# A change to a kernel

A Trainium2 kernel in raw Bass. Each change is traced through the code before it is run; then its result is given, and at the end why.

## The inputs

The reference program's inputs, by name, type and shape:

~~~text
L0_attn_x: float32 [4, 512, 256]
L0_attn_W_q: float32 [256, 256]
L0_attn_W_k: float32 [256, 256]
L0_attn_W_v: float32 [256, 256]
L0_attn_W_o: float32 [256, 256]
L0_ffn_Wr: float32 [256, 12]
L0_ffn_br: float32 [12]
L0_ffn_w1: float32 [12, 256, 640]
L0_ffn_b1: float32 [12, 640]
L0_ffn_w2: float32 [12, 640, 256]
L0_ffn_b2: float32 [12, 256]
L0_ffn_Wp1: float32 [256, 128]
L0_ffn_bp1: float32 [128]
L0_ffn_Wp2: float32 [128, 1]
L0_ffn_bp2: float32 [1]
L1_attn_kv_k: float32 [32, 128, 256]
L1_attn_kv_v: float32 [32, 128, 256]
L1_attn_Wq: float32 [256, 256]
L1_attn_Wo: float32 [256, 256]
L1_ffn_gate_w: float32 [8, 256]
L1_ffn_w_gate: float32 [8, 256, 176]
L1_ffn_w_up: float32 [8, 256, 176]
L1_ffn_w_down: float32 [8, 176, 256]
L1_ffn_shgate_w: float32 [256]
L1_ffn_shw_gate: float32 [256, 352]
L1_ffn_shw_up: float32 [256, 352]
L1_ffn_shw_down: float32 [352, 256]
~~~

## The kernel

This version passes the check below. Parts that the changes do not touch are left out, as marked.

~~~python
from contextlib import ExitStack
import concourse.bass as bass
from concourse import mybir
F32 = mybir.dt.float32
F32R = mybir.dt.float32r
BF16 = mybir.dt.bfloat16
F16 = mybir.dt.float16
U32 = mybir.dt.uint32
I32 = mybir.dt.int32
ACT = mybir.ActivationFunctionType
ALU = mybir.AluOpType
X = mybir.AxisListType.X
P = 128
D = 256
KD = D // P
NB = 4
S = 512
NT = NB * S // P
TB = S // P
EPS = 1e-5
E0, TOP0, I0 = 12, 3, 640
NI = I0 // P
PAIRS = TOP0 * NT
NBLK = (TOP0 * NB * S + E0 * (P - 1)) // P
HEADS, DH = 16, 16
KEYS = 4096
NKT = KEYS // P
HG = 4
NG = HEADS // HG
PARTS = 3
QP = 2
SIDE = 3
HALF = 64
ROWS = SIDE * DH + QP
Q_PART = [0, 0, 1]
K_PART = [0, 1, 0]
NP = HG // 2
# ... lines 38 to 44 left out
def build(nc, a, out):
    with ExitStack() as ctx:
        arrivals = ctx.enter_context(ExitStack())
        def sb(name, shape, dt=F32, stack=ctx, side=None):
            return stack.enter_context(nc.sbuf_tensor(name, shape, dt, side=side))
        def sem(name):
            return ctx.enter_context(nc.semaphore(name))
        ps = ctx.enter_context(nc.psum_tensor("banks", [P, 8, 512], F32))
        kparts = nc.dram_tensor("key_parts", [QP, D, KEYS], F32, kind="Internal").ap()
        qparts = nc.dram_tensor("query_parts", [QP, D, NB * S], F32, kind="Internal").ap()
        normed = nc.dram_tensor("normed_rows", [NB * S, D], F32, kind="Internal").ap()
        placed = nc.dram_tensor("expert_rows", [TOP0 * NB * S + NBLK * P, D], F32, kind="Internal").ap()
        x = sb("x", [P, NT, D])
        ident = sb("ident", [P, P])
        xn = sb("xn", [P, TB, D])
        xnT = sb("xnT", [P, KD, S])
        mhalf = sb("mhalf", [P, TB])
        acc = sb("acc", [P, NT, D])
# ... lines 63 to 65 left out
        ones = sb("ones", [P, P])
# ... lines 67 to 69 left out
        wqt = sb("wqt", [P, KD, D])
# ... lines 71 to 99 left out
            def wait(self):
                self.dve.wait_ge(step, self.n)
        def f32(t):
            return t.bitcast(F32)
# ... lines 104 to 107 left out
                self.meanvar = sb("meanvar" + tag, [P, TB, 2], F32, stack)
                self.vareps = sb("vareps" + tag, [P, TB], F32, stack)
                self.rstd = sb("rstd" + tag, [P, TB], F32, stack)
# ... lines 111 to 134 left out
        def norm_scalar(act, n, L):
            act.wait_ge(L.turned, n + 1)
            for k in range(KD):
                nc.scalar.copy(L.xnT[:, k, :], ps[:, L.bank + k, :]).then_inc(L.taken, 1)
# ... lines 139 to 147 left out
        main = Lane("", 0, xn, xnT, ctx, ctx)
# ... lines 149 to 182 left out
        with ExitStack() as l0:
# ... lines 184 to 206 left out
            def load_x(sp, h):
                tiles = slice(h * NT // 2, (h + 1) * NT // 2)
# ... lines 209 to 253 left out
            with ExitStack() as at:
# ... lines 255 to 279 left out
                with nc.Block() as block:
# ... lines 281 to 302 left out
                    def _(pe):
# ... lines 304 to 309 left out
                        def qkv(L, it):
                            B = L.bank
# ... lines 312 to 442 left out
                    def _(dve):
# ... lines 444 to 450 left out
                        def add_result(c, it):
                            L = lanes[c]
                            rows = rows_of(it, c)
# ... lines 454 to 871 left out
        with ExitStack() as l1:
            l1_used = []
            def l1_sems(names):
                made = [l1.enter_context(nc.semaphore(n)) for n in names.split()]
                l1_used.extend(made)
                return made
            kst = [sb(f"kst{i}", [P, NP, KEYS], F32R, l1) for i in range(2)]
            qst = [sb(f"qst{i}", [P, NP, S], F32R, l1) for i in range(NB)]
# ... lines 880 to 894 left out
            q_loaded = l1_sems(" ".join(f"q_loaded{i}" for i in range(NB)))
# ... lines 896 to 899 left out
            q_mm, q_taken, q_split, q_left, q_stored = l1_sems("q_mm q_taken q_split q_left q_stored")
            def load_ones(sp, i, done):
                for r in range(2):
                    row = r * HALF + SIDE * DH
                    sp.dma_start(f32(kst[i][row:row + QP]).rearrange("o h c -> o (h c)").rearrange("o (n c) -> o n c", c=P),
                                 ones[0:QP, :].unsqueeze(1).to_broadcast([QP, NP * KEYS // P, P])).then_inc(done, 16)
            def load_keys_in_turn(sp, i, g, done, before):
                n = before
                for r in range(2):
                    for s in range(SIDE):
                        sp.wait_ge(done, 16 * n)
                        src = kparts[K_PART[s]].rearrange("(q a r) c -> a r q c", a=2, r=DH)[r, :, g * NP:(g + 1) * NP, :]
                        sp.dma_start(f32(kst[i][r * HALF + s * DH:r * HALF + (s + 1) * DH]), src).then_inc(done, 16)
                        n += 1
                sp.wait_ge(done, 16 * n)
            def load_keys(sp, i, g, done, cols=slice(0, KEYS)):
                for r in range(2):
                    for s in range(SIDE):
                        src = kparts[K_PART[s]].rearrange("(q a r) c -> a r q c", a=2, r=DH)[r, :, g * NP:(g + 1) * NP, :]
                        sp.dma_start(f32(kst[i][r * HALF + s * DH:r * HALF + (s + 1) * DH, :, cols]), src[:, :, cols]).then_inc(done, 16)
            def load_values(sp, g, h):
# ... lines 921 to 927 stand in the diff
            def load_query_parts(sp, i, g):
                for r in range(2):
                    for s in range(SIDE):
                        src = qparts[Q_PART[s]].rearrange("(q a r) c -> a r q c", a=2, r=DH)[r, :, g * NP:(g + 1) * NP,
                                                                                            i * S:(i + 1) * S]
                        sp.dma_start(f32(qst[i][r * HALF + s * DH:r * HALF + (s + 1) * DH]), src).then_inc(q_loaded[i], 16)
            def load_zeros(sp, i):
                for r in range(2):
                    row = r * HALF + SIDE * DH
                    sp.dma_start(f32(qst[i][row:row + QP]).rearrange("o h s -> o (h s)").rearrange("o (n c) -> o n c", c=ZC),
                                 zeros[:].unsqueeze(1).to_broadcast([QP, NP * S // ZC, ZC])).then_inc(q_loaded[i], 16)
            def load_queries(sp, i, g):
                load_query_parts(sp, i, g)
                load_zeros(sp, i)
            def store_maxima(sp, H):
                sp.wait_ge(rows_ready, H + 1)
                sp.dma_start(maxima.rearrange("r s (n q j) -> q (r s n) j", q=4, j=32), mrows[:]).then_inc(rows_out, 16)
            def load_maxima(sp, H):
                sp.wait_ge(rows_out, 16 * (H + 1))
                B, h = divmod(H, NP)
                for r in range(2):
                    row = r * HALF + SIDE * DH
                    sp.dma_start(f32(qst[B % NB][row:row + QP, h, :]), maxima[r][:, h * S:(h + 1) * S]).then_inc(rows_in, 16)
            NU = TB * (KEYS // 512) * NP
            NH = NU // NP
            fold = maxp[:].rearrange("p r h t k -> p (r h t k)")[:, 0:2 * VR]
            def max_unit(u, i, keys, base):
                qt, kb, hp = u // 16, (u % 16) // 2, u % 2
                for r in range(2):
                    rows = slice(r * HALF, r * HALF + ROWS)
# ... lines 958 to 968 left out
            def max_total(H):
                return nc.vector.tensor_reduce(new_maxima(H), maxp[:, :, H % NP], X, ALU.max, negate=True)
# ... lines 971 to 973 left out
            def max_low(dve, H):
                dve.wait_ge(high_done, H + 1)
                nc.vector.tensor_tensor(new_parts(H, 1), new_maxima(H), f32(new_parts(H, 0)), ALU.subtract).then_inc(low_done, 1)
            def max_turned(dve, H):
                dve.wait_ge(low_done, H + 1)
# ... lines 979 to 984 stand in the diff
                rows_flat = TOP0 * TB * D
                spare_keys = f32(kst[1][:].rearrange("p h c -> p (h c)"))
                spare_probs = pring[:].rearrange("p n c -> p (n c)")
# ... lines 988 to 1016 stand in the diff
                    if k == KD - 1:
                        mm.then_inc(q_mm, 1)
                def take_queries(act, b):
                    for m in range(KD):
                        act.wait_ge(q_mm, KD * b + m + 1)
                        if m == 0:
                            act.wait_ge(q_stored, 16 * KD * b)
                        nc.scalar.copy(qsp[:, 0, m], ps[:, 2 + m, :]).then_inc(q_split, 1)
                        if b >= 2:
                            act.wait_ge(q_left, KD * (b - 1) + m + 1)
                        nc.scalar.copy(qf[:, m, :], ps[:, 2 + m, :]).then_inc(q_taken, 1)
                def leave(pool, b, m):
# ... lines 1029 to 1034 stand in the diff
                    sp.dma_start(qparts[:, m * P:(m + 1) * P, b * S:(b + 1) * S].rearrange("s p c -> p s c"),
                                 f32(qsp[:, :, m, :])).then_inc(q_stored, 16)
                with nc.Block() as block:
                    @block.sync
                    def _(sp):
# ... lines 1040 to 1042 left out
                        sp.wait_ge(zeros_set, 1)
                        load_zeros(sp, 0)
                        load_ones(sp, 0, keys_in0)
# ... lines 1046 to 1072 stand in the diff
                        for s in range(YO):
                            pool.wait_ge(y_out[s], 16 * len(range(s, NBLK, YO)))
                        nc.gpsimd.memset(zeros[:], 0.0).then_inc(zeros_set, 1)
                        nc.gpsimd.memset(pairs2[:], 1.0)
# ... lines 1077 to 1100 stand in the diff
                            return mm
                        def hidden_factor(n, c0, c1, bank):
                            pe.wait_ge(pooled_done, n + 1)
                            for m in range(KD):
                                mm = nc.tensor.matmul(ps[:, bank, 8:8 + c1 - c0], wp1[:, m, :], pooled[:, m, c0:c1],
                                                      start=(m == 0), stop=(m == KD - 1))
                            mm.then_inc(phi_mm, 1)
# ... lines 1108 to 1115 stand in the diff
                        norm_tensor(pe, 0, main)
                        pe.wait_ge(main.taken, KD)
                        for m in range(KD):
                            for k in range(KD):
                                query_piece(m, k)
                        for i in range(TB):
                            mm = pool_tokens(1, i, 6)
                        mm.then_inc(pooled_mm, 1)
# ... lines 1124 to 1131 stand in the diff
                                    turn_tile(pe, b, i, main)
# ... lines 1133 to 1145 stand in the diff
                                pe.wait_ge(phi_done, 2)
                            if u == TB * FEW // 512:
                                pe.wait_ge(keys_in1, 16 * 2 * SIDE)
                            max_unit(first_unit(u), 0, kst[0], 4 + 2 * (u % 2)).then_inc(max_mm, 1)
# ... lines 1150 to 1156 stand in the diff
                                    mm.then_inc(pooled_mm, 1)
                            if u == FAC_HIDDEN:
                                hidden_factor(2, 2, NB, POOLED_BANK)
                            if u == FAC_SUMMED:
                                summed_factor(2, 2, NB, POOLED_BANK)
                    @block.scalar
                    def _(act):
                        def exp_of(n, c0, c1):
                            act.wait_ge(phi_done, n + 1)
                            nc.scalar.activation(ephi[:, c0:c1], phi[:, c0:c1], ACT.Exp, scale=-1.0).then_inc(ephi_done, 1)
                        for s in block0_used:
                            act.sem_clear(s)
                        exp_of(0, 0, 1)
# ... lines 1170 to 1189 stand in the diff
                                                        ).then_inc(erows_done, 1)
                        def factor_step(i, n, c0, c1, bank):
                            g = slice(c0, c1)
                            if i == 0:
                                dve.wait_ge(pooled_mm, n + 1)
                                nc.vector.tensor_scalar(pooled[:, :, g], ps[:, bank:bank + KD, g], 1.0 / S, None, ALU.mult).then_inc(pooled_done, 1)
                            elif i == 1:
                                dve.wait_ge(phi_mm, 2 * n + 1)
                                ch(nc.vector.tensor_scalar(hp[:, g], ps[:, bank, 8:8 + c1 - c0], bp1[:, 0:1], 0.0, ALU.add, ALU.max))
                            elif i == 2:
                                ch.wait()
                                nc.vector.tensor_scalar(gp[:, g], hp[:, g], wp2[:, 0:1], None, ALU.mult).then_inc(gp_done, 1)
                            elif i == 3:
                                dve.wait_ge(phi_mm, 2 * n + 2)
                                nc.vector.tensor_scalar(phi[:, g], ps[:, bank, 16:16 + c1 - c0], bp2[:, 0:1], None, ALU.add).then_inc(phi_done, 1)
                            elif i == 4:
                                dve.wait_ge(ephi_done, n + 1)
# ... lines 1207 to 1213 left out
                            else:
                                ch.wait()
                                nc.vector.tensor_scalar(fac[:, g], fac[:, g], 1.0, None, ALU.add).then_inc(fac_done, 1)
# ... lines 1217 to 1219 left out
                        def residual(b, n):
                            tiles = slice(TB * b, TB * (b + 1))
                            dve.wait_ge(fac_done, n + 1)
                            ch(nc.vector.scalar_tensor_tensor(out=x[:, tiles, :], in0=acc[:, tiles, :], scalar=fac[:, b:b + 1],
                                                              in1=x[:, tiles, :], op0=ALU.mult, op1=ALU.add))
                            ch.wait()
                        def stats_of(b):
                            tiles = slice(TB * b, TB * (b + 1))
                            for t in range(TB):
                                nc.vector.bn_stats(main.stats[:, t, :], x[:, TB * b + t, :]).then_inc(main.stats_done, 1)
                            dve.wait_ge(main.stats_done, TB * (b + 1))
                            for t in range(TB):
                                nc.vector.bn_aggr(meanvar[:, TB * b + t, :], main.stats[:, t, :]).then_inc(main.aggr_done, 1)
# ... lines 1233 to 1238 stand in the diff
                        dve.wait_ge(main.rstd_done, 1)
                        for t in range(TB):
                            nc.vector.tensor_scalar(xn[:, t, :], x[:, t, :], meanvar[:, t, 0:1], rstd[:, t:t + 1],
                                                    ALU.subtract, ALU.mult).then_inc(main.norm_done, 1)
                        add_rows(1)
                        for m in range(KD):
                            dve.wait_ge(q_mm, m + 1)
                            nc.vector.tensor_copy(qsp[:, 0, m], ps[:, 2 + m, :]).then_inc(q_split, 1)
                            dve.wait_ge(q_split, m + 1)
                            nc.vector.tensor_tensor(qsp[:, 1, m], ps[:, 2 + m, :], f32(qsp[:, 0, m]), ALU.subtract).then_inc(q_left, 1)
                        factors(1, 1, 2, 6)
                        residual(1, 1)
                        stats_of(1)
                        for u in range(NH):
                            if u in ADD:
# ... lines 1254 to 1262 stand in the diff
                        dve.wait_ge(parts_set, 1)
                        max_total(0).then_inc(max_done, 1)
                        max_high(dve, 0)
                        max_low(dve, 0)
                        max_turned(dve, 0)
                        steps[0] = ch.n
                held0.close()
            wgu = sb("wgu", [P, KD, E1, 2, H1], F32, arrivals, "right")
# ... lines 1271 to 1276 stand in the diff
            STAGES = NP * BATCHES
            NM = NKT // 2
            def schedule():
                plan = [[] for _ in range(STAGES * NM)]
                for H in range(STAGES - 1):
                    begin, end = H * NM - (AHEAD if H else 0), (H + 1) * NM - AHEAD
# ... lines 1283 to 1288 stand in the diff
                return plan
            EARLY = 6
            plan = schedule()
            first = [("max", 1, u) for u in range(EARLY)]
            tail = [("turn_out", STAGES - 1, 0), ("turn_back", STAGES - 1, 0)]
            stage_in, score_mm, exp_done, value_mm, sums_taken, unit_mm, unit_taken, sums_in, rec_done, recs_out, spread_in, out_done, packed, late_in, odd_in, added, fold_made = \
                l1_sems("stage_in score_mm exp_done value_mm sums_taken unit_mm unit_taken sums_in rec_done recs_out spread_in "
# ... lines 1296 to 1303 left out
            def wait_unit(eng, n):
                eng.wait_ge(unit_taken, n + 1)
# ... lines 1306 to 1319 left out
            def pack(sp, H):
                B, h = divmod(H, NP)
                g, i = divmod(B, NB)
                sp.wait_ge(out_done, H + 1)
                for j in range(2):
                    row = (g % 2) * HG * DH + (2 * h + j) * DH
                    sp.dma_start(aT[row:row + DH, i, g // 2, :], osb[VR * j:VR * j + DH, :]).then_inc(packed, 16)
            def load_key_part(sp, n, g):
                r, s = divmod(n, SIDE)
                src = kparts[K_PART[s]].rearrange("(q a r) c -> a r q c", a=2, r=DH)[r, :, g * NP:(g + 1) * NP, :]
                sp.dma_start(f32(kst[g % 2][r * HALF + s * DH:r * HALF + (s + 1) * DH]), src).then_inc(stage_in, 16)
            def halves(G):
                ev = plan[G]
                return ev[:(len(ev) + 1) // 2], ev[(len(ev) + 1) // 2:]
            with nc.Block() as block:
                @block.sync
                def _(sp):
                    for H in range(STAGES):
                        B, h = divmod(H, NP)
# ... lines 1339 to 1353 stand in the diff
                                sp.dma_start(wgate[:], a["gateT"].rearrange("(k p) e -> p k e", p=P)).then_inc(gate_in, 16)
                                for k in range(KD):
                                    for f, w in enumerate(("wg", "wu")):
                                        sp.dma_start(wgu[:, k, :, f, :], a[w][k * P:(k + 1) * P, 0:E1 * H1].rearrange("p (e h) -> p e h", e=E1)
# ... lines 1358 to 1362 left out
                        if g + 1 < NG:
                            if H - NP * NB * g < 2 * SIDE:
                                load_key_part(sp, H - NP * NB * g, g + 1)
                            if h == 0:
                                if g and i == 0:
                                    sp.wait_ge(value_mm, NKT * B)
# ... lines 1369 to 1372 left out
                        if H + 1 < STAGES:
                            store_maxima(sp, H + 1)
                            load_maxima(sp, H + 1)
                            sp.wait_ge(rows_in, 16 * 2 * (H + 2))
                        if g + 1 < NG and i < NB - 1 and h == 1:
                            sp.wait_ge(score_mm, NKT * HG * (B + 1))
                            load_queries(sp, i, g + 1)
                    for b in range(2, NB - 1):
                        store_rows(sp, b, NB)
                    sp.wait_ge(rows1_out, 16 * (NB - 1))
# ... lines 1383 to 1389 stand in the diff
                            norm_pool(pool, NB + 1, main)
                        pool.wait_ge(added, H + 1)
                        pool.wait_ge(spread_in, 16 * 2 * (H + 1))
                        nc.gpsimd.tensor_tensor(osb[0:2 * VR], osb[0:2 * VR], bc[:], ALU.mult).then_inc(out_done, 1)
                        if H == STAGES - 3:
                            norm_pool(pool, NB, main)
                    norm_pool(pool, NB + 2, main)
                @block.tensor
                def _(pe):
                    units = 0
                    def scores(H, m, j):
                        B, h = divmod(H, NP)
# ... lines 1402 to 1411 left out
                        rows = slice((j % 2) * HALF, (j % 2) * HALF + ROWS)
                        nc.tensor.matmul(ps[:, score_bank(n), :], kst[g % 2][rows, h, kt * P:(kt + 1) * P], qst[i][rows, h, :],
                                         start=True, stop=True).then_inc(score_mm, 1)
                    def values(G, half):
                        H, m = divmod(G, NM)
                        B, h = divmod(H, NP)
# ... lines 1418 to 1431 left out
                    def front_products(pe, b, n, bank):
                        if n in (2, 4):
                            wait_unit(pe, units - 1)
                        if n in (0, 1):
                            if n == 0:
                                pe.wait_ge(packed, 16 * HG * (BATCHES - NB + b + 1))
# ... lines 1438 to 1441 left out
                        elif n in (2, 3):
                            pe.wait_ge(main.norm_done, TB * (NB + b + 1))
                            for t in range(TB):
                                mm = nc.tensor.transpose(ps[:, bank, t * P:(t + 1) * P], xn[:, t, (n - 2) * P:(n - 1) * P], ident[:])
                        else:
                            pe.wait_ge(gate_in, 16)
# ... lines 1448 to 1453 stand in the diff
                        if units >= 2:
                            wait_unit(pe, units - 2)
                        if units >= LAST_UNIT:
                            wait_unit(pe, units - 1)
                        if kind == "max":
# ... lines 1459 to 1468 stand in the diff
                            pe.wait_ge(sums_taken, i + 1)
                            pe.wait_ge(fold_made, 1)
                            for t in range(TB):
                                mm = nc.tensor.matmul(ps[:, base, t * 2 * VR:(t + 1) * 2 * VR], osb[:, t * P:(t + 1) * P], fold,
                                                      start=True, stop=True)
                        else:
                            for t in range(TB):
                                mm = nc.tensor.transpose(ps[:, base, t * P:(t + 1) * P], outT[:, t * P:(t + 1) * P], ident[:])
# ... lines 1477 to 1510 left out
                def _(act):
                    for G in range(STAGES * NM):
# ... lines 1513 to 1518 left out
                        for j in range(HG):
# ... lines 1520 to 1523 left out
                            nc.scalar.activation(pring[:, n % (2 * HG), :], ps[:, score_bank(n), :], ACT.Exp,
                                                 scale=float(DH) ** -0.5).then_inc(exp_done, 1)
                    act.wait_ge(value_mm, NM * STAGES)
# ... lines 1527 to 1529 left out
                def _(dve):
                    ch = Chain(dve, steps[0])
                    units = 0
                    def unit(kind, i, u):
                        nonlocal units
                        base = unit_bank(units)
                        dve.wait_ge(unit_mm, units + 1)
                        if kind == "max":
                            max_reduce(NP * u + i % NP, i, base).then_inc(unit_taken, 1)
                            if u == NH - 1:
                                wait_unit(dve, units)
                                max_total(i).then_inc(max_done, 1)
# ... lines 1542 to 1547 stand in the diff
                            view = ps[:, base, 0:TB * 2 * VR].rearrange("p (t h c) -> p t h c", t=TB, h=2)
                            ch(nc.vector.reciprocal(orec[:], view[:, :, :, DH]))
                            ch.wait()
                            dst = outT[:].rearrange("p (t q h d) -> p t q h d", t=TB, q=2, h=HG)[:, :, (NG - 1) % 2, HG - 2:HG]
                            for t in range(TB):
                                w = nc.vector.tensor_tensor(dst[:, t], view[:, t, :, 0:DH],
                                                            orec[:, t, :].unsqueeze(2).to_broadcast([P, 2, DH]), ALU.mult)
                            w.then_inc(unit_taken, 1)
                        else:
# ... lines 1557 to 1562 stand in the diff
                    def front_results(b, n, bank):
                        rows = lambda t: x[:, TB * b + t, :]
                        if n in (2, 3):
                            nc.vector.tensor_copy(xT1[b][:, n % 2, :], ps[:, bank, :]).then_inc(unit_taken, 1)
                        elif n in (0, 1):
                            t = TB * b + 2 * n
                            nc.vector.tensor_tensor(x[:, t:t + 2, :].rearrange("p t d -> p (t d)"),
                                                    x[:, t:t + 2, :].rearrange("p t d -> p (t d)"), ps[:, bank, :],
                                                    ALU.add).then_inc(unit_taken, 1)
                            if n == 1:
                                wait_unit(dve, units)
                                norm_stats(dve, NB + b, rows, main)
                                dve.wait_ge(main.rstd_done, NB + b + 1)
                                if b:
                                    dve.wait_ge(rows1_out, 16 * b)
                                for t in range(TB):
                                    nc.vector.tensor_scalar(xn[:, t, :], rows(t), main.meanvar[:, t, 0:1], main.rstd[:, t:t + 1],
                                                            ALU.subtract, ALU.mult).then_inc(main.norm_done, 1)
# ... lines 1581 to 1596 left out
        with ExitStack() as l3:
# ... lines 1598 to 1667 left out
            with nc.Block() as block:
                @block.sync
                def _(sp):
# ... lines 1671 to 1676 left out
                    for b in range(NB):
                        for k in range(TOP1):
                            r0 = k * NB * S + b * S
# ... lines 1680 to 2075 left out
~~~

## The check

Each version is built for the chip and then run in the instruction-level simulator with its race detector on. The run must end, and the outputs must be finite and agree with the reference within bounds. A version can fail by a data race, a semaphore race, a deadlock, NaN or inf, wrong values, a read of memory that it has not written, or a refusal by the build. The simulator fills memory that was never written with NaN and refuses most reads of bytes that still belong to an earlier tile. The race detector takes semaphore waits and drains, with what follows from them, as order. Queue order serves between TensorE's matmuls and transposes, except in the row-tile case below; on another engine it does not order a compute instruction's write after an earlier compute instruction's read, whatever the distance. It also counts as data races, when nothing orders them, two engines on one PSUM bank and 32-partition quadrant, reads included; two matmuls from different row tiles of one tiling mode into one bank and quadrant; and two Pool instructions in which different Q7 cores both read or both write the same 16 partitions, the cores being counted from each operand's start partition. A wait on an engine's compute instruction covers its earlier compute instructions. Most reads of SBUF or PSUM bytes last written under another tensor's name are refused, padding included.

## Change 1, to the kernel above

~~~diff
--- before.py
+++ after.py
@@ -921,7 +921,7 @@
                 c = (g * HG + h) * DH
                 sp.dma_start(vcur[g % 2][:, :, h, 0:DH], a["v"].rearrange("(t p) d -> p t d", p=P)[:, :, c:c + DH]
                              ).then_inc(v_loaded[g % 2], 16)
-            ZC = 64
+            ZC = 32
             zeros = sb("zeros", [QP, ZC], F32, l1)
             zeros_set, = l1_sems("zeros_set")
             Q_DMAS = 2 * (SIDE + 1)
@@ -979,6 +979,22 @@
                 if H:
                     dve.wait_ge(rows_out, 16 * H)
                 nc.vector.transpose(mrows[:], f32(mparts[:]).rearrange("p r s n -> p (r s n)")).then_inc(rows_ready, 1)
+            meanvar = sb("meanvar4", [P, NT, 2], F32, l1)
+            vareps = sb("vareps4", [P, NT], F32, l1)
+            rstd = vareps
+            def pow_of(pool, b):
+                tiles = slice(TB * b, TB * (b + 1))
+                pool.wait_ge(main.var_done, b + 1)
+                nc.gpsimd.tensor_tensor(rstd[:, tiles], vareps[:, tiles], mhalf[:], ALU.pow).then_inc(main.rstd_done, 1)
+            def apply_of(pool, b):
+                pool.wait_ge(main.rstd_done, b + 1)
+                if b == 1:
+                    pool.wait_ge(main.turned, 1)
+                elif b == 3:
+                    pool.wait_ge(q_split, KD * 2 + 1)
+                for t in range(TB * b, TB * (b + 1)):
+                    nc.gpsimd.tensor_scalar(xn[:, t - TB * b, :], x[:, t, :], meanvar[:, t, 0:1], rstd[:, t:t + 1],
+                                            ALU.subtract, ALU.mult).then_inc(main.norm_done, 1)
             with ExitStack() as qs:
                 qf = sb("qf", [P, KD, S], F32, qs)
                 qsp = sb("qsp", [P, QP, KD, S], F32R, qs)
@@ -988,29 +1004,27 @@
                 last_rows = sb("last_rows", [P, rows_flat], F32, qs)
                 sums_flat = [spare_keys[:, 0:rows_flat], spare_keys[:, rows_flat:2 * rows_flat], spare_probs[:, 0:rows_flat], last_rows[:]]
                 expert_sums = [f.rearrange("p (k t d) -> p k t d", k=TOP0, t=TB) for f in sums_flat]
-                meanvar = sb("meanvar4", [P, NT, 2], F32, qs)
-                vareps = sb("vareps4", [P, NT], F32, qs)
-                rstd = sb("rstd4", [P, NT], F32, qs)
                 pooled = sb("pooled", [P, KD, NB], F32, qs)
                 hp, gp, ephi, phi = (sb(n, [P, NB], F32, qs) for n in ("hp", "gp", "ephi", "phi"))
                 erows_in = l1_sems(" ".join(f"erows_in{c}" for c in range(NB)))
-                erows_done, parts_set, pooled_mm, pooled_done, gp_done, phi_done, phi_mm, ephi_done, fac_done = l1_sems(
-                    "erows_done parts_set pooled_mm pooled_done gp_done phi_done phi_mm ephi_done fac_done")
+                first_in = l1_sems(" ".join(f"first_in{k}" for k in range(TOP0)))
+                bias_summed, q_direct, rows_added, pool_add, erows_done, parts_set, pooled_mm, pooled_done, gp_done, phi_done, phi_mm, ephi_done, fac_done = l1_sems(
+                    "bias_summed q_direct rows_added pool_add erows_done parts_set pooled_mm pooled_done gp_done phi_done phi_mm ephi_done fac_done")
                 keys_in1, = l1_sems("keys_in1")
                 FEW = KEYS // 4
-                ADD = {1: 2, 3: 3}
-                POOLED, POOLED_BANK = {2: (2, 0), 3: (2, 2), 5: (3, 0), 6: (3, 2)}, 2
-                FAC_HIDDEN, FAC_SUMMED = 8, 10
-                FACTOR = {7: 0, 9: 1, 10: 2, 12: 3, 13: 4, 14: 5, 15: 6, 16: 7}
-                LATE = {17: 2, 18: 3}
-                PIECE = {u0 + i if i < TB else u1 + i - TB: (b, i) for b, u0, u1 in ((1, 4, 13), (2, 20, 25), (3, 29, NH + 1))
-                         for i in range(TB + KD * KD)}
+                ADD = {1: 2}
+                POOLED, POOLED_BANK = {14: (2, 0), 15: (2, 2), 16: (3, 0), 17: (3, 2)}, 0
+                FAC_HIDDEN, FAC_SUMMED = 19, 21
+                FACTOR = {18: 0, 20: 1, 21: 2, 23: 3, 24: 4, 25: 5, 26: 6, 27: 7}
+                RESIDUAL = {28: 2, 30: 3}
+                PIECE = {u0 + i if i < TB else u1 + i - TB: (b, i) for b, u0, u1 in ((1, 5, 10),) for i in range(TB + KD * KD)}
                 def first_unit(n):
                     return 16 * (n % TB) + 2 * (n // TB)
                 def load_sums(sp, c):
                     for k in range(TOP0):
                         r0 = k * NB * S + c * S
-                        sp.dma_start(expert_sums[c][:, k], placed[r0:r0 + S].rearrange("(t p) d -> p t d", p=P)).then_inc(erows_in[c], 16)
+                        sp.dma_start(expert_sums[c][:, k], placed[r0:r0 + S].rearrange("(t p) d -> p t d", p=P)
+                                     ).then_inc(erows_in[c] if c else first_in[k], 16)
                 def query_piece(m, k):
                     mm = nc.tensor.matmul(ps[:, 2 + m, :], wqt[:, k, m * P:(m + 1) * P], xnT[:, k, :],
                                           start=(k == 0), stop=(k == KD - 1))
@@ -1029,6 +1043,11 @@
                     pool.wait_ge(q_split, KD * b + m + 1)
                     pool.wait_ge(q_taken, KD * (b - 1) + m + 1)
                     nc.gpsimd.tensor_tensor(qsp[:, 1, m], qf[:, m], f32(qsp[:, 0, m]), ALU.subtract).then_inc(q_left, 1)
+                def place_queries(sp, h, s):
+                    for r in range(2):
+                        head = 2 * h + r
+                        sp.dma_start(f32(qst[0][r * HALF + s * DH:r * HALF + (s + 1) * DH, h, :]),
+                                     f32(qsp[head * DH:(head + 1) * DH, Q_PART[s], 0, :])).then_inc(q_direct, 16)
                 def store_half(sp, b, m):
                     sp.wait_ge(q_split, KD * b + m + 1)
                     sp.wait_ge(q_left, KD * b + m + 1)
@@ -1046,27 +1065,28 @@
                         load_keys(sp, 0, 0, keys_in0, slice(0, FEW))
                         for c in range(1, NB):
                             load_sums(sp, c)
+                        sp.wait_ge(q_split, 1)
+                        for s in range(2):
+                            place_queries(sp, 0, s)
+                        sp.wait_ge(q_left, 1)
+                        place_queries(sp, 0, 2)
+                        load_keys(sp, 0, 0, keys_in1, slice(FEW, KEYS))
+                        for s in range(SIDE):
+                            place_queries(sp, 1, s)
                         store_half(sp, 0, 0)
-                        sp.wait_ge(q_stored, 16)
-                        load_query_parts(sp, 0, 0)
-                        load_keys(sp, 0, 0, keys_in1, slice(FEW, KEYS))
                         store_half(sp, 0, 1)
-                        for b in range(1, NB):
-                            if b == NB - 1:
-                                store_maxima(sp, 0)
-                                load_maxima(sp, 0)
-                            store_half(sp, b, 0)
-                            if b < NB - 1:
-                                sp.wait_ge(q_stored, 16 * (KD * b + 1))
-                                load_queries(sp, b, 0)
-                            store_half(sp, b, 1)
-                            if b == 1:
-                                for h in range(HG):
-                                    load_values(sp, 0, h)
+                        store_half(sp, 1, 0)
+                        sp.wait_ge(q_stored, 16 * (KD + 1))
+                        load_queries(sp, 1, 0)
+                        store_half(sp, 1, 1)
+                        for h in range(HG):
+                            load_values(sp, 0, h)
+                        store_maxima(sp, 0)
+                        load_maxima(sp, 0)
                         sp.wait_ge(rows_in, 16 * 2)
-                        sp.wait_ge(q_stored, 16 * KD * NB)
-                        for b in range(1, NB - 1):
-                            sp.wait_ge(q_loaded[b], 16 * Q_DMAS)
+                        sp.wait_ge(q_stored, 16 * KD * 2)
+                        sp.wait_ge(q_direct, 16 * 4 * SIDE)
+                        sp.wait_ge(q_loaded[1], 16 * Q_DMAS)
                         sp.wait_ge(v_loaded[0], 16 * HG)
                     @block.gpsimd
                     def _(pool):
@@ -1077,24 +1097,25 @@
                         nc.gpsimd.memset(f32(mparts[:].rearrange("p r s n -> p (r s n)")), 0.0).then_inc(parts_set, 1)
                         for i in range(2):
                             nc.gpsimd.memset(vcur[i][:, :, :, DH], 1.0)
-                        def pow_of(b):
-                            tiles = slice(TB * b, TB * (b + 1))
-                            pool.wait_ge(main.var_done, b + 1)
-                            nc.gpsimd.tensor_tensor(rstd[:, tiles], vareps[:, tiles], mhalf[:], ALU.pow).then_inc(main.rstd_done, 1)
-                        pow_of(0)
-                        for b in range(1, NB):
-                            pow_of(b)
-                            pool.wait_ge(main.rstd_done, b + 1)
-                            pool.wait_ge(main.turned, b)
-                            for t in range(TB * b, TB * (b + 1)):
-                                nc.gpsimd.tensor_scalar(xn[:, t - TB * b, :], x[:, t, :], meanvar[:, t, 0:1], rstd[:, t:t + 1],
-                                                        ALU.subtract, ALU.mult).then_inc(main.norm_done, 1)
-                            for m in range(KD):
-                                leave(pool, b, m)
+                        pow_of(pool, 0)
+                        pow_of(pool, 1)
+                        apply_of(pool, 1)
+                        tiles = slice(TB * 3, TB * 4)
+                        pool.wait_ge(erows_in[3], 16 * TOP0)
+                        for k in range(TOP0):
+                            if k:
+                                pool.wait_ge(pool_add, k)
+                            w = nc.gpsimd.tensor_tensor(acc[:, tiles, :], acc[:, tiles, :], expert_sums[3][:, k], ALU.add)
+                            w.then_inc(pool_add if k < TOP0 - 1 else rows_added, 1)
+                        for m in range(KD):
+                            leave(pool, 1, m)
                     @block.tensor
                     def _(pe):
                         def pool_tokens(c, i, bank):
-                            pe.wait_ge(erows_done, TB * c + i + 1)
+                            if c == NB - 1:
+                                pe.wait_ge(rows_added, 1)
+                            else:
+                                pe.wait_ge(erows_done, TB * (c - 1) + i + 1)
                             for m in range(KD):
                                 mm = nc.tensor.matmul(ps[:, bank + m, c:c + 1], acc[:, TB * c + i, m * P:(m + 1) * P],
                                                       ones[:, 0:1], start=(i == 0), stop=(i == TB - 1))
@@ -1108,8 +1129,16 @@
                         def summed_factor(n, c0, c1, bank):
                             pe.wait_ge(gp_done, n + 1)
                             nc.tensor.matmul(ps[:, bank, 16:16 + c1 - c0], ones[:], gp[:, c0:c1], start=True, stop=True).then_inc(phi_mm, 1)
-                        for i in range(TB):
-                            mm = pool_tokens(0, i, 2)
+                        for k in range(-1, TOP0):
+                            if k >= 0:
+                                pe.wait_ge(first_in[k], 16)
+                            for i in range(TB):
+                                rows = acc[:, i] if k < 0 else expert_sums[0][:, k, i]
+                                for m in range(KD):
+                                    mm = nc.tensor.matmul(ps[:, 2 + m, 0:1], rows[:, m * P:(m + 1) * P], ones[:, 0:1],
+                                                          start=(k < 0 and i == 0), stop=(k == TOP0 - 1 and i == TB - 1))
+                            if k < 0:
+                                mm.then_inc(bias_summed, 1)
                         mm.then_inc(pooled_mm, 1)
                         hidden_factor(0, 0, 1, 2)
                         summed_factor(0, 0, 1, 2)
@@ -1124,8 +1153,9 @@
                         hidden_factor(1, 1, 2, 6)
                         summed_factor(1, 1, 2, 6)
                         pe.wait_ge(keys_in0, 16 * (2 * SIDE + 2))
-                        pe.wait_ge(q_loaded[0], 16 * Q_DMAS)
-                        for u in range(NH + 5):
+                        pe.wait_ge(q_loaded[0], 16 * 2)
+                        pe.wait_ge(q_direct, 16 * 2 * SIDE)
+                        for u in range(NH):
                             if u in PIECE:
                                 b, i = PIECE[u]
                                 if i < TB:
@@ -1133,13 +1163,8 @@
                                 else:
                                     if i == TB:
                                         pe.wait_ge(main.taken, KD * (b + 1))
-                                        if b == 1:
-                                            pe.wait_ge(phi_done, 3)
-                                        else:
-                                            pe.wait_ge(q_taken, KD * (b - 1))
+                                        pe.wait_ge(q_left, KD)
                                     query_piece((i - TB) // KD, (i - TB) % KD)
-                            if u >= NH:
-                                continue
                             if u >= 2:
                                 pe.wait_ge(max_taken, u - 1)
                             elif u == 1:
@@ -1150,7 +1175,7 @@
                             if u in POOLED:
                                 c, i0 = POOLED[u]
                                 if (c, i0) == (2, 0):
-                                    pe.wait_ge(q_left, KD)
+                                    pe.wait_ge(main.taken, 2 * KD)
                                 for i in range(i0, i0 + 2):
                                     mm = pool_tokens(c, i, POOLED_BANK)
                                 if (c, i0) == (NB - 1, 2):
@@ -1170,20 +1195,27 @@
                         norm_scalar(act, 0, main)
                         exp_of(1, 1, 2)
                         norm_scalar(act, 1, main)
+                        act.wait_ge(q_direct, 16 * 4 * SIDE)
+                        take_queries(act, 1)
                         exp_of(2, 2, NB)
-                        take_queries(act, 1)
-                        for b in range(2, NB):
-                            norm_scalar(act, b, main)
-                            take_queries(act, b)
                     @block.vector
                     def _(dve):
                         ch = Chain(dve, steps[0])
                         def add_rows(c):
                             tiles = slice(TB * c, TB * (c + 1))
-                            dve.wait_ge(erows_in[c], 16 * TOP0)
+                            if c:
+                                dve.wait_ge(erows_in[c], 16 * TOP0)
                             for k in range(TOP0 - 1):
+                                if c == 0:
+                                    dve.wait_ge(first_in[k], 16)
+                                    if k == 0:
+                                        dve.wait_ge(bias_summed, 1)
                                 ch(nc.vector.tensor_tensor(acc[:, tiles, :], acc[:, tiles, :], expert_sums[c][:, k], ALU.add))
                                 ch.wait()
+                            if c == 0:
+                                dve.wait_ge(first_in[TOP0 - 1], 16)
+                                ch(nc.vector.tensor_tensor(acc[:, tiles, :], acc[:, tiles, :], expert_sums[c][:, TOP0 - 1], ALU.add))
+                                return
                             for i in range(TB):
                                 t = TB * c + i
                                 nc.vector.tensor_tensor(acc[:, t, :], acc[:, t, :], expert_sums[c][:, TOP0 - 1, i], ALU.add
@@ -1233,6 +1265,7 @@
                             dve.wait_ge(main.aggr_done, TB * (b + 1))
                             nc.vector.tensor_scalar(vareps[:, tiles], meanvar[:, tiles, 1], EPS, None, ALU.add).then_inc(main.var_done, 1)
                         add_rows(0)
+                        ch.wait()
                         factors(0, 0, 1, 2)
                         residual(0, 0)
                         stats_of(0)
@@ -1254,9 +1287,9 @@
                                 add_rows(ADD[u])
                             if u in FACTOR:
                                 factor_step(FACTOR[u], 2, 2, NB, POOLED_BANK)
-                            if u in LATE:
-                                residual(LATE[u], 2)
-                                stats_of(LATE[u])
+                            if u in RESIDUAL:
+                                residual(RESIDUAL[u], 2)
+                                stats_of(RESIDUAL[u])
                             dve.wait_ge(max_mm, u + 1)
                             max_reduce(first_unit(u), 0, 4 + 2 * (u % 2)).then_inc(max_taken, 1)
                         dve.wait_ge(max_taken, NH)
@@ -1271,6 +1304,9 @@
             wsgu = sb("wsgu", [P, KD, 2, HS1], F32, arrivals, "right")
             wsd = sb("wsd", [P, SC, D], F32, arrivals, "right")
             aT = acc[:].rearrange("p t d -> p (t d)").rearrange("p (b k s) -> p b k s", b=NB, k=KD)
+            late_q = wgu[:].rearrange("p k e f h -> p (k e f h)")[:, 0:QP * KD * S].bitcast(F32R).rearrange("p (q k s) -> p q k s", q=QP, k=KD)
+            LATE = {2: 1, 3: 3}
+            LATE_AT = [1, 3, 6, 9]
             FRONTS = [[11, 12, 14, 15, 16], [17, 18, 20, 21, 22], [23, 24, 27, 28, 29]]
             AHEAD = 4
             BATCHES = NG * NB
@@ -1283,6 +1319,9 @@
                     done = 0 if H else EARLY
                     for u in range(done, NH):
                         plan[begin + (u - done) * (end - begin) // (NH - done)].append(("max", H + 1, u))
+                for c, H in LATE.items():
+                    for n, m in enumerate(LATE_AT):
+                        plan[H * NM + m].append(("late", c, n))
                 for b, kts in enumerate(FRONTS):
                     for n, kt in enumerate(kts):
                         plan[(BATCHES - 1) * NKT + kt].append(("front", b, n))
@@ -1339,15 +1378,24 @@
                         g, i = divmod(B, NB)
                         if H == STAGES - 1:
                             store_rows(sp, 0, NB)
+                        c = {LATE[c] + 1: c for c in LATE}.get(H, 0)
+                        if c:
+                            for m in range(KD):
+                                sp.wait_ge(q_left, KD * c + m + 1)
+                                sp.dma_start(qparts[:, m * P:(m + 1) * P, c * S:(c + 1) * S].rearrange("s p c -> p s c"),
+                                             f32(late_q[:, :, m, :])).then_inc(q_stored, 16)
                         if H:
                             fold_tiles(sp, H - 1)
                             fold_sums(sp, H - 1)
+                        if c:
+                            sp.wait_ge(q_stored, 16 * KD * (c + 1))
+                            load_queries(sp, c, 0)
                         if H == STAGES - 1:
                             store_rows(sp, 1, NB)
                         if H == NP * NB * g:
                             if g:
                                 sp.wait_ge(score_mm, NKT * HG * B)
-                            load_queries(sp, NB - 1, g)
+                                load_queries(sp, NB - 1, g)
                             if g == 0:
                                 load_ones(sp, 1, stage_in)
                             if g == NG - 1:
@@ -1383,7 +1431,12 @@
                     sp.wait_ge(late_in, 16 * (4 * KD + 2))
                 @block.gpsimd
                 def _(pool):
+                    pow_of(pool, 2)
+                    apply_of(pool, 2)
                     for H in range(STAGES - 1):
+                        if H == LATE[3] - 1:
+                            pow_of(pool, 3)
+                            apply_of(pool, 3)
                         pool.wait_ge(odd_in, 16 * (H + 1))
                         nc.gpsimd.tensor_tensor(osb[0:2 * VR], osb[0:2 * VR], odd[:], ALU.add).then_inc(added, 1)
                         if H == STAGES - 2:
@@ -1448,6 +1501,19 @@
                             for t in range(TB):
                                 mm = router(bank, b, t)
                         return mm
+                    def late_products(c, n, bank):
+                        if n < KD:
+                            pe.wait_ge(main.norm_done, TB * (c + 1))
+                            for t in range(TB):
+                                mm = nc.tensor.transpose(ps[:, bank, t * P:(t + 1) * P], xn[:, t, n * P:(n + 1) * P], ident[:])
+                            turned_at[c] = units
+                        else:
+                            wait_unit(pe, turned_at[c])
+                            for k in range(KD):
+                                mm = nc.tensor.matmul(ps[:, bank, :], wqt[:, k, (n - KD) * P:(n - KD + 1) * P], xnT[:, k, :],
+                                                      start=(k == 0), stop=(k == KD - 1))
+                        return mm
+                    turned_at = {}
                     def unit(kind, i, u):
                         nonlocal units
                         base = unit_bank(units)
@@ -1459,10 +1525,12 @@
                             B, h = divmod(i, NP)
                             g = B // NB
                             if u == 0 and h == 0:
-                                pe.wait_ge(q_loaded[B % NB], 16 * Q_DMAS * (g + 1))
+                                pe.wait_ge(q_loaded[B % NB], 16 * (Q_DMAS * (g + 1) - (0 if B % NB else 2 * SIDE)))
                                 if B % NB == 0:
                                     pe.wait_ge(stage_in, 16 * (2 * SIDE * g + 2))
                             mm = max_unit(NP * u + h, B % NB, kst[g % 2], base)
+                        elif kind == "late":
+                            mm = late_products(i, u, base)
                         elif kind == "front":
                             mm = front_products(pe, i, u, base)
                         elif kind == "turn_out":
@@ -1542,6 +1610,8 @@
                                 max_high(dve, i)
                                 max_low(dve, i)
                                 max_turned(dve, i)
+                        elif kind == "late":
+                            late_results(i, u, base)
                         elif kind == "front":
                             front_results(i, u, base)
                         elif kind == "turn_out":
@@ -1557,6 +1627,19 @@
                             rows = slice((NG - 1) % 2 * HG * DH + 2 * DH, (NG - 1) % 2 * HG * DH + HG * DH)
                             nc.vector.tensor_copy(aT[rows, NB - 1, (NG - 1) // 2, :], ps[rows, base, :]).then_inc(unit_taken, 1)
                         units += 1
+                    def late_results(c, n, bank):
+                        m = n % KD
+                        if n < KD:
+                            nc.vector.tensor_copy(xnT[:, m, :], ps[:, bank, :]).then_inc(unit_taken, 1)
+                        else:
+                            if c == 3 and m == 0:
+                                dve.wait_ge(q_stored, 16 * KD * 3)
+                            nc.vector.tensor_copy(late_q[:, 0, m], ps[:, bank, :]).then_inc(q_split, 1)
+                            dve.wait_ge(q_split, KD * c + m + 1)
+                            nc.vector.tensor_tensor(late_q[:, 1, m], ps[:, bank, :], f32(late_q[:, 0, m]), ALU.subtract
+                                                    ).then_inc(q_left, 1)
+                            dve.wait_ge(q_left, KD * c + m + 1)
+                            nc.vector.engine_nop().then_inc(unit_taken, 1)
                     def reciprocals(H):
                         dve.wait_ge(sums_in, 16 * 2 * (H + 1))
                         nc.vector.reciprocal(sums[:], sums[:]).then_inc(rec_done, 1)
~~~

### Trace

1. Hunks in the diff's order.
- `ZC` 64 to 32: `zeros` becomes [2,32], `load_zeros` repeats it.
- `meanvar`, `vareps` move to `l1`; `rstd = vareps`; `pow_of`, `apply_of` become shared functions.
- New semaphores `first_in` (three), `bias_summed`, `q_direct`, `rows_added`, `pool_add`; new tables ADD, POOLED, FACTOR, RESIDUAL, PIECE.
- `place_queries`: DMAs qsp to `qst[0]` on `q_direct`.
- Sync of block 0: direct placement of query block 0, round trip through `qparts` only for block 1.
- Pool: adds expert rows of block 3; applies the norm only for block 1.
- PE: first pooling reads `expert_sums[0]`; PIECE only for b=1; pooled bank is 0.
- Scalar: blocks 2 and 3 dropped. Vector: `add_rows(0)` per `first_in`.
- Main block: `late_q` in `wgu`, "late" units for c=2 at H=1 and c=3 at H=3, stores and loads at H=2 and H=4, Pool norms, `q_loaded` count, `late_results`.

2. Zeros. [2, NP*S//32, 32] = [2, 32, 32] covers 2*512 elements per partition. `zeros` is set by the memset that `zeros_set` covers, so the new width closes.

3. In-place power. `vareps[:, tiles]` is written by Vector, then `var_done`; Pool waits `var_done >= b+1`, writes the same elements back and increments `rstd_done`. Block b's tiles are disjoint from block b+1's, and later readers wait `rstd_done`. With `rstd4` gone and `zeros` halved, the space growth in `l1` is a few hundred bytes; the total cannot be formed.

4. First pooling. Does Vector overwrite `acc[:, 0:4]` while PE reads it? PE's k=-1 pass ends with `bias_summed`, and Vector's k=0 addition waits for it. Each k waits its own `first_in[k] >= 16`, one DMA per semaphore. Banks 2 and 3 each start once (k=-1, i=0) and stop at k=2, i=3. `add_rows(0)` returns with a `ch` outstanding, and `ch.wait()` follows at the call.

5. `erows_done`. It now counts c=1 (1..4) and c=2 (5..8); `TB*(c-1)+i+1` matches. c=3 waits `rows_added`, which Pool raises after k=2, each addition waiting on `pool_add` from the one before. `residual(3, 2)` follows `fac_done`, which follows the pooling of c=3, hence `rows_added`.

6. PSUM banks. POOLED at u=14 uses banks 0 and 1, where block 1's transposes stood; the `main.taken >= 4` wait covers the Scalar reads. PIECE's queries (u=10..13) use banks 2 and 3; `q_left >= 2` covers Vector's last reads of block 0. Max units stay on 4..7. Pooled columns c=2 then c=3 are groups run in sequence, so a clear of bits by the second harms no open sum.

7. Geometry of `place_queries(sp, h, s)`. Head 2h+r, rows head*16..+16 of m=0; `load_query_parts` takes row q*32+a*16, the same. `Q_PART` [0,0,1]: s=0,1 need `q_split >= 1`, s=2 needs `q_left >= 1`; both waits stand before. Every `qst[0]` row used is filled.

8. Counts on `q_direct`. Issue order on the sync queue: `place_queries(0,0)`, `(0,1)` four DMAs; `(0,2)` two; six key loads on `keys_in1`; then `(1,0)`, `(1,1)`, `(1,2)`, six more on the same `q_direct`. Total 12*16 = 192. PE has `pe.wait_ge(q_direct, 16 * 2 * SIDE)`, that is 96, and then reads `qst[0][rows, 0]`. Is 96 met only by the first six? The sync stream has no wait on `q_direct` between the sixth and the seventh: the only waits there, `q_split` and `q_left`, stand before, and `load_keys` waits for nothing. So twelve DMAs may be in flight when PE waits.
The Trainium skill's DMA page says completion is not FIFO per issuing engine, that engines post their +1 separately, and that when DMAs in flight share one semaphore a wait can be met by a later one's increments. On those terms 96 can be reached with an h=0 part still landing. Scalar's 192 and the sync end wait are totals and sound, but PE's is not a total.

9. Does another edge cover it? PE also waits `keys_in0` (8 DMAs, all) and `q_loaded[0] >= 32` (two zero loads, all). Neither follows from the direct DMAs. Key loads `keys_in1` sit between in issue order only. The PE wait for `keys_in1` comes at u = TB*FEW//512 = 8, after units 0..7 have read the queries. Nothing closes it. The other new DMA waits are totals of what has been issued: `q_stored` 16*(KD+1) stands before `store_half(1,1)`.

10. Late path. At H=1, n=0,1 transpose xn (`norm_done >= 12`), Vector fills xnT; n=2,3 wait `unit_taken` of the second transpose's unit. `turned_at[c]` is overwritten at n=1, so both are covered. Vector's `q_split` goes 4 to 5, 6. Pool's `apply_of(3)` waits `q_split >= 5`, by when both c=2 transposes have read xn. `late_q` for c=3 waits `q_stored >= 96`, all six stores issued so far. `engine_nop` raises `unit_taken` after the `q_left` wait, hence after both PSUM reads. One PSUM operand per Vector instruction is legal.

11. Deadlock. Sync at H=2 waits `q_left` 5 and 6 from stage 1, folds H=1, then loads block 2. The first max unit for i=4 falls at plan index 3*16-4 = 44, in stage 2, and waits `q_loaded[2]` of 128, whose issuing follows stage 1's late units and the fold of H=1. Pool's H=2 pass reaches `apply_of(3)` after `added` 2, and stage 3 needs it. The lines of `fold_tiles` and `fold_sums` are left out; no cycle shows. `wgu`'s own load comes at g=NG-1, long after the last store is waited on; its width is on left-out lines.

12. `q_loaded[0]`: 2 at g=0, then 8 per group: 16*(8*(g+1)-6) gives 32, 160, which matches the issue.

13. Weighing. The rest closes on counts. The open place is PE's 96 on `q_direct`, met before the first max unit by increments of up to twelve unordered DMAs. It is a semaphore wait that different increments can meet; the read of `qst[0]` behind it would be the matching data race, but the semaphore is the cause. The forecast is a semaphore race; a pass remains possible only if same-queue DMAs are counted as ordered.

Verdict before the run: it fails with a semaphore race (chance of passing: 27 in 100).

### Result

The version failed with a semaphore race.

~~~text
SemaphoreRace: SP (I-9134) increments semaphore 254:q_direct from 96 to 112 and is not ordered after PE (I-9286)'s wait for it >= 96, which can be met by SP (I-9121) (incremented it to 16), SP (I-9122) (incremented it to 32), SP (I-9123) (incremented it to 48), SP (I-9124) (incremented it to 64), SP (I-9126) (incremented it to 80), SP (I-9127) (incremented it to 96) and also by SP (I-9122) (incremented it to 32), SP (I-9123) (incremented it to 48), SP (I-9124) (incremented it to 64), SP (I-9126) (incremented it to 80), SP (I-9127) (incremented it to 96) and this update: on hardware the wait may pass after either.
~~~

## Trying a fix

Step 8 found this fault, and step 9 that no other edge covers it. SP's I-9134, taking `q_direct` from 96 to 112, is likely the first `place_queries(sp, 1, s)` DMA; PE's I-9286 is the wait for 96. A repair can order the seventh increment after the first six. A wait in the sync stream does so without another semaphore.

~~~diff
--- before.py
+++ after.py
@@ -1072,4 +1072,5 @@
                         place_queries(sp, 0, 2)
                         load_keys(sp, 0, 0, keys_in1, slice(FEW, KEYS))
+                        sp.wait_ge(q_direct, 16 * 2 * SIDE)
                         for s in range(SIDE):
                             place_queries(sp, 1, s)
~~~

Only six `q_direct` DMAs precede the new wait for 96, so it needs all of them, and the seventh is ordered after the increments that PE counts. Scalar's 192 stays a total. No deadlock enters, since those six need only `q_split` and `q_left`, already waited for. No semaphore or byte is added. The remaining risk is a second fault hidden so far, in the late query path or on left-out lines; the printed counts there close, so a pass is likelier. Chance of passing: 77 in 100.

The patched version passed the check.

The run confirms that one wait, `sp.wait_ge(q_direct, 16 * 2 * SIDE)`, removes the race and that the forecast's feared second fault did not show; the patched version was not run on a chip. The patch cures the fault, since the seventh increment now follows the counted six. It gives up the overlap of the `h` = 0 placements with the `h` = 1 placements and the later sync work, while the key loads still overlap. No other printed place needs mending.

## Why change 1 failed

A wait for part of a semaphore's increments is sound when each later increment is ordered after the wait, or after the increments that it counts. The check follows this rule, and issue order of DMAs on one queue gives neither.

Before the change, query block 0 went through `load_query_parts` and `load_zeros` on `q_loaded[0]`, and PE waited for `16 * Q_DMAS`, the total of all eight DMAs, so no later increment could stand in for one of them.

A chip could be harmed. The Trainium skill's DMA page says engines finish independently, and that DMAs in flight sharing one semaphore can fill a count before the earlier data lands, with stale reads seen on trn2. PE could then read unfinished `qst[0]` rows of `h` = 0. The harm here is not run, but nothing printed excludes it.

The trace in hindsight. The verdict before the run was right. Steps 8 and 9 decided it, and both hold.

Step 3 is false in "the space growth in `l1` is a few hundred bytes": `meanvar` (128) and `vareps` (64) add 192 bytes per partition and `zeros` gives back 128, so the growth is 64 before any padding.

Step 11 rested partly on left-out lines (`fold_tiles`, `fold_sums`, the width of `wgu`). The patched version keeps the late path unchanged and passes, which settles that doubt for the simulator. Step 13's doubt whether one queue orders its DMAs is settled by the message for these increments of `q_direct`: it does not. The data race named beside the semaphore was not reported.

To carry over. When DMAs share a semaphore and a consumer waits for less than the total, check that each later increment is ordered after that wait or after the increments that it counts. Where neither holds, let the issuing queue wait for that count before the next increment, or give each set its own semaphore.
